# A change to a kernel

A Trainium2 kernel in Tile for eight cores. Each change is traced through the code before it is run; then its result is given, and at the end why.

## The inputs

From the reference program:

~~~python
kernel_name = 'mk_adaln_d1_jaxref_r4_47b42b'
~~~

The reference program's inputs, by name, type and shape, before any split over the cores:

~~~text
L0_attn_input_: bfloat16 [4, 512, 512]
L0_attn_in_proj_w: bfloat16 [3136, 512]
L0_attn_conv1d_weight: bfloat16 [2048, 1, 4]
L0_attn_conv1d_bias: bfloat16 [2048]
L0_attn_z_bias: bfloat16 [1024]
L0_attn_D: bfloat16 [64]
L0_attn_out_proj_w: bfloat16 [512, 1024]
L0_ffn_weight: bfloat16 [512, 512]
L0_ffn_bias: bfloat16 [512]
L0_c: bfloat16 [4, 512]
L0_wmod: bfloat16 [512, 3072]
~~~

## The kernel

This version passes the check below.

~~~python
import numpy as np
import ml_dtypes
import concourse.bass as bass
import concourse.tile as tile
from concourse import mybir
from concourse.libnrt import ArmIdentity
from concourse.kernels.custom_comms.operand import get_peer_info
F32 = mybir.dt.float32
BF = mybir.dt.bfloat16
AF = mybir.ActivationFunctionType
OP = mybir.AluOpType
ET = mybir.EngineType
NARMS = 128
BIG = 1.0e30
def input_shard_spec():
    ab = ("core_a", "core_b")
    return {
        "L0_attn_input_": (ab, None, None),
        "L0_c": (ab, None),
    }
I32 = mybir.dt.int32
def _consts():
    bf = ml_dtypes.bfloat16
    i = np.arange(128)
    same = (i[:, None] // 64) == (i[None, :] // 64)
    tri = ((i[:, None] <= i[None, :]) & same).astype(np.float32)
    striu = ((i[:, None] > i[None, :]) & same).astype(np.float32)
    ind = np.zeros((128, 2, 128), np.float32)
    ind[:64, 0, :] = 1.0
    ind[64:, 1, :] = 1.0
    f32c = np.concatenate([tri, striu, ind.reshape(128, 256)], axis=1)
    ohe = np.zeros((64, 4, 128), np.float32)
    for g in range(4):
        for m in range(128):
            ohe[(m // 16) * 4 + g, g, m] = -1.0
            ohe[32 + (m // 16) * 4 + g, g, m] = -1.0
    roh = np.zeros((16, 8, 64), np.float32)
    for r in range(16):
        roh[r, r % 8, :] = 1.0
    lc = np.zeros((68, 2, 64), np.float32)
    for k in range(64):
        lc[k, :, k + 1:] = 0.0
        for z in range(64):
            if z > k:
                lc[k, :, z] = -BIG
    for cp in range(2):
        for hl in range(2):
            lc[64 + cp * 2 + hl, cp, :] = -1.0
    roh = np.repeat(roh[:, :, None, :], 16, axis=2)
    return f32c.astype(bf), ohe.reshape(64, 512).astype(bf), roh.reshape(16, 8192).astype(bf), lc.reshape(68, 128).astype(bf)
def kernel(tc, ins, outs):
    nc = tc.nc
    x_d = ins["L0_attn_input_"]
    w_d = ins["L0_attn_in_proj_w"]
    cw_d = ins["L0_attn_conv1d_weight"]
    cb_d = ins["L0_attn_conv1d_bias"]
    zb_d = ins["L0_attn_z_bias"]
    D_d = ins["L0_attn_D"]
    wo_d = ins["L0_attn_out_proj_w"]
    wf_d = ins["L0_ffn_weight"]
    fb_d = ins["L0_ffn_bias"]
    c_d = ins["L0_c"]
    wm_d = ins["L0_wmod"]
    out_d = outs[0]
    f32c_np, ohe_np, roh_np, lc_np = _consts()
    f32c_d = nc.inline_tensor(f32c_np)
    ohe_d = nc.inline_tensor(ohe_np)
    roh_d = nc.inline_tensor(roh_np)
    lc_d = nc.inline_tensor(lc_np)
    scr = nc.dram_tensor("s_scr", (64, 512), BF)
    par_s = nc.sync.partition_id() % 2
    par_g = nc.gpsimd.partition_id() % 2
    par_p = nc.tensor.partition_id() % 2
    ds = bass.ds
    arms = [ArmIdentity(k, n=NARMS) for k in range(NARMS)]
    by_logical = {a.logical: a for a in arms}
    groups = [list(range(8))]
    def peer(arm, r):
        base = arm.logical - arm.logical % 8
        return get_peer_info(arm.pa, by_logical[base + r].pa)
    from contextlib import ExitStack
    with ExitStack() as es:
        sb = es.enter_context(tc.sbuf_pool(name="sb", bufs=1))
        wk = es.enter_context(tc.sbuf_pool(name="wk", bufs=2))
        ek = es.enter_context(tc.sbuf_pool(name="ek", bufs=5))
        el = es.enter_context(tc.sbuf_pool(name="el", bufs=8))
        ps = es.enter_context(tc.psum_pool(name="ps", bufs=8))
        rg = sb.tile([128, 2, 4, 128], BF, name="rg")
        fin = sb.tile([128, 8, 2, 512], BF, name="fin")
        cc = es.enter_context(tc.collective(replica_groups=groups, shared_outs=[rg[:], fin[:]], sems=5))
        es.enter_context(tc.manual_schedule(engines={ET.PE, ET.Activation, ET.DVE, ET.SP, ET.Pool}))
        def pf(name):
            return ps.tile([128, 512], F32, name=name, tag="b")
        def pb(name):
            return ps.tile([128, 1024], BF, name=name, tag="b")
        V, A, G = nc.vector, nc.scalar, nc.gpsimd
        x = sb.tile([128, 4, 512], BF, name="x", tag="m_x")
        x_v = x_d[0].rearrange("(t p) d -> p t d", p=128)
        cT = sb.tile([128, 4], BF, name="cT")
        A.dma_start(out=cT[:], in_=c_d[0].rearrange("(k p) -> p k", p=128))
        nc.sync.dma_start(out=x[:, 0:2], in_=x_v[:, 0:2])
        nc.sync.dma_start(out=x[:, 2:4], in_=x_v[:, 2:4])
        wn = sb.tile([128, 12, 512], BF, name="wn", tag="m_wn")
        wdt = sb.tile([32, 512], BF, name="wdt")
        def wload(dst, base, blocks, step):
            nc.sync.dma_start(
                out=dst,
                in_=w_d[ds(base + par_s * step, blocks * 128), :].rearrange("(b p) d -> p b d", p=128),
            )
        wm1 = sb.tile([128, 4, 1024], BF, name="wm1", tag="m_w1")
        wm_v = wm_d.rearrange("(k p) e -> p k e", p=128)
        nc.sync.dma_start(out=wm1[:, 0:2], in_=wm_v[:, 0:2, 0:1024])
        nc.sync.dma_start(out=wm1[:, 2:4], in_=wm_v[:, 2:4, 0:1024])
        wload(wn[:, 4:6, :], 1024, 2, 256)
        wload(wn[:, 6:8, :], 1536, 2, 256)
        nc.sync.dma_start(out=wdt[:], in_=w_d[ds(3072 + par_s * 32, 32), :])
        cw = sb.tile([128, 8, 4], BF, name="cw")
        cbt = sb.tile([128, 8], BF, name="cbt")
        zbt = sb.tile([128, 4], BF, name="zbt")
        regions = ((0, 4, 0, 512), (4, 2, 1024, 256), (6, 2, 1536, 256))
        for (o, n, base, step) in regions:
            nc.sync.dma_start(out=cbt[:, o:o + n],
                              in_=cb_d[ds(base + par_s * step, n * 128)].rearrange("(b p) -> p b", p=128))
        f32c = sb.tile([128, 512], BF, name="f32c")
        nc.sync.dma_start(out=f32c[:], in_=f32c_d[:, :])
        tri = f32c[:, 0:128]
        striu = f32c[:, 128:256]
        wload(wn[:, 0:4, :], 0, 4, 512)
        wload(wn[:, 8:12, :], 2048, 4, 512)
        R = sb.tile([84, 8, 16, 64], BF, name="R")
        L = sb.tile([84, 16, 128], BF, name="L")
        nc.sync.dma_start(out=R[68:84].rearrange("p h a s -> p (h a s)"), in_=roh_d[:, :])
        nc.sync.dma_start(out=L[0:68], in_=lc_d[:, :].unsqueeze(1).to_broadcast([68, 16, 128]))
        ohe_t = sb.tile([64, 4, 128], BF, name="ohe")
        nc.sync.dma_start(out=ohe_t[:].rearrange("p g m -> p (g m)"), in_=ohe_d[:, :])
        ident = sb.tile([128, 128], BF, name="ident")
        G.memset(ident[:], 1.0)
        G.affine_select(out=ident[:], in_=ident[:], pattern=[[-1, 128]], compare_op=OP.is_equal,
                        fill=0.0, base=0, channel_multiplier=1)
        eps = sb.tile([128, 1], F32, name="eps")
        dmy = sb.tile([128, 1], F32, name="dmy")
        G.memset(eps[:], 1e-5)
        for (o, n, base, step) in regions:
            G.dma_start(out=cw[:, o:o + n, :],
                        in_=cw_d[ds(base + par_g * step, n * 128), 0, :].rearrange("(b p) k -> p b k", p=128))
        raw = sb.tile([128, 8, 515], BF, name="raw", tag="m_raw")
        G.memset(raw[:, :, 0:3], 0.0)
        dg = sb.tile([128, 12, 128], BF, name="dg")
        DGI = {5: 0, 7: 1, 3: 2}
        VCONV = (4, 6, 0)
        SCONV = (1, 2)
        def rfill(a):
            G.tensor_copy(out=R[0:64, a:a + 4].rearrange("k h a s -> k (h a) s"),
                          in_=ident[0:64, 0:64].unsqueeze(1).to_broadcast([64, 64, 64]))
        rfill(0)
        cwf = sb.tile([128, 8, 4], F32, name="cwf")
        G.tensor_copy(out=cwf[:], in_=cw[:])
        cbf = sb.tile([128, 8], F32, name="cbf")
        G.tensor_copy(out=cbf[:], in_=cbt[:])
        rfill(4)
        G.dma_start(out=zbt[:], in_=zb_d[ds(par_g * 512, 512)].rearrange("(b p) -> p b", p=128))
        Db = sb.tile([128, 32], BF, name="Db")
        G.dma_start(out=Db[:], in_=D_d[ds(par_g * 32, 32)].partition_broadcast(128))
        fbt = sb.tile([128, 4], BF, name="fbt")
        G.dma_start(out=fbt[:], in_=fb_d[:].rearrange("(b p) -> p b", p=128))
        for o in (5, 7, 3):
            G.affine_select(
                out=dg[:, DGI[o] * 4:DGI[o] * 4 + 4, :],
                in_=cw[:, o:o + 1, :].rearrange("p b k -> p (b k)").unsqueeze(2).to_broadcast([128, 4, 128]),
                pattern=[[0, 4], [-1, 128]], compare_op=OP.is_equal, fill=0.0, base=0,
                channel_multiplier=1,
            )
        zbf = sb.tile([128, 4], F32, name="zbf")
        G.tensor_copy(out=zbf[:], in_=zbt[:])
        Xp = sb.tile([128, 4, 16, 64], BF, name="Xp")
        wmg = sb.tile([128, 4, 1024], BF, name="wmg", tag="m_g")
        won = sb.tile([128, 2, 4, 512], BF, name="won")
        wo_v = wo_d.rearrange("(b p) e -> p b e", p=128)
        wfn = sb.tile([128, 4, 512], BF, name="wfn")
        xm = sb.tile([128, 2, 512], BF, name="xm")
        def wg(i):
            nc.sync.dma_start(out=wmg[:, :, i * 512:(i + 1) * 512], in_=wm_v[:, :, 1024 + i * 1536:1536 + i * 1536])
        def late1():
            nc.sync.dma_start(out=wfn[:], in_=wf_d.rearrange("(b p) e -> p b e", p=128))
            nc.sync.dma_start(out=won[:, 0], in_=wo_v[:, :, ds(par_s * 512, 512)])
        def late2():
            nc.sync.dma_start(out=won[:, 1], in_=wo_v[:, :, ds((1 - par_s) * 512, 512)])
            for r in range(2):
                nc.sync.dma_start(out=xm[:, r, :], in_=x_d[0, ds(r * 256 + par_s * 128, 128), :])
        scT = sb.tile([128, 4], BF, name="scT")
        A.activation(out=scT[:], in_=cT[:], func=AF.Silu)
        def warm(n, w=128):
            junk = pf("junk")
            for _ in range(n):
                nc.tensor.matmul(junk[:, 0:w], lhsT=ident[:], rhs=ident[:, 0:w], start=True, stop=True)
        A.activation(out=dmy[:], in_=eps[:], func=AF.Sqrt)
        st1 = sb.tile([128, 4, 6], F32, name="st1")
        mv1 = sb.tile([128, 4, 2], F32, name="mv1")
        sd1 = sb.tile([128, 4], F32, name="sd1")
        rs1 = sb.tile([128, 4], F32, name="rs1")
        nm1 = sb.tile([128, 1], F32, name="nm1")
        xn = sb.tile([128, 4, 512], BF, name="xn", tag="m_xn")
        def xnorm(t):
            V.tensor_scalar(out=xn[:, t, :], in0=x[:, t, :], scalar1=mv1[:, t, 0:1], scalar2=rs1[:, t:t + 1],
                            op0=OP.subtract, op1=OP.mult)
        for tp in range(2):
            for t in (2 * tp, 2 * tp + 1):
                V.bn_stats(out=st1[:, t, :], in_=x[:, t, :])
            if tp == 1:
                V.reciprocal(out=rs1[:, 0:2], in_=sd1[:, 0:2])
            for t in (2 * tp, 2 * tp + 1):
                V.bn_aggr(out=mv1[:, t, :], in_=st1[:, t, :])
            A.activation(out=sd1[:, 2 * tp:2 * tp + 2], in_=mv1[:, 2 * tp:2 * tp + 2, 1], func=AF.Sqrt, bias=eps[:])
        V.scalar_tensor_tensor(out=nm1[:], in0=mv1[:, 1, 0:1], scalar=-1.0, in1=rs1[:, 1:2], op0=OP.mult, op1=OP.mult)
        xnorm(0)
        A.activation(out=xn[:, 1, :], in_=x[:, 1, :], func=AF.Identity, scale=rs1[:, 1:2], bias=nm1[:])
        V.reciprocal(out=rs1[:, 2:4], in_=sd1[:, 2:4])
        xnorm(2)
        xnorm(3)
        def evac(eng, out, in_):
            if eng is A:
                A.copy(out=out, in_=in_)
            else:
                V.tensor_copy(out=out, in_=in_)
        WT = sb.tile([128, 4, 1536], BF, name="WT")
        wtd = sb.tile([128, 4, 32], BF, name="wtd")
        def wtrans(bp, eng):
            tps = pb("wtps")
            v = tps[:].rearrange("p (b k q) -> p b k q", b=2, k=4)
            for b2 in range(2):
                for k in range(4):
                    nc.tensor.transpose(v[:, b2, k, :], wn[:, bp * 2 + b2, k * 128:(k + 1) * 128], ident[:])
            if eng is None:
                return v
            evac(eng, WT[:, :, bp * 256:(bp + 1) * 256].rearrange("p k (b q) -> p b k q", b=2), v)
        def wdt_trans():
            tpd = pb("wtps")
            vd = tpd[:, 0:128].rearrange("p (k q) -> p k q", k=4)
            for k in range(4):
                nc.tensor.transpose(vd[:, k, :], wdt[:, k * 128:(k + 1) * 128], ident[0:32, 0:32])
            A.copy(out=wtd[:], in_=vd)
        mps = pf("mps")
        def mods1(ks):
            for k in ks:
                for j in range(8):
                    nc.tensor.matmul(mps[:, j:j + 1], lhsT=wm1[:, k, j * 128:(j + 1) * 128], rhs=scT[:, k:k + 1],
                                     start=(k == 0 and j == 0), stop=(k == 3), skip_group_check=True)
        jk = pf("junk")
        nc.tensor.matmul(jk[0:64, 0:64], lhsT=ident[:, ds(par_p, 64)], rhs=ident[:, 0:64], start=True, stop=True)
        warm(104, 48)
        mods1((0, 1))
        warm(10)
        def hot(n):
            junk = pf("junk")
            for _ in range(n):
                nc.tensor.matmul(junk[:], lhsT=ident[:], rhs=WT[:, 0, 0:512], start=True, stop=True)
        hv = []
        def htrans(tp):
            tps = pb("hps")
            v = tps[:].rearrange("p (t k q) -> p t k q", t=2, k=4)
            hv.append(v)
            for t2 in range(2):
                for k in range(4):
                    nc.tensor.transpose(v[:, t2, k, :], xn[:, tp * 2 + t2, k * 128:(k + 1) * 128], ident[:])
        htrans(0)
        mods1((2, 3))
        htrans(1)
        mod1 = sb.tile([128, 8], F32, name="mod1")
        V.tensor_copy(out=mod1[:, 0:4], in_=mps[:, 0:4])
        V.tensor_scalar(out=mod1[:, 4:8], in0=mps[:, 4:8], scalar1=1.0, scalar2=None, op0=OP.add)
        hT = sb.tile([128, 4, 512], BF, name="hT", tag="m_h")
        for tp in range(2):
            for k in range(4):
                o = hT[:, k, tp * 256:(tp + 1) * 256].rearrange("p (t q) -> p t q", t=2)
                if tp == 1 and k < 3:
                    A.activation(out=o, in_=hv[tp][:, :, k, :], func=AF.Identity, scale=mod1[:, 4 + k:5 + k],
                                 bias=mod1[:, k:k + 1])
                else:
                    V.tensor_scalar(out=o, in0=hv[tp][:, :, k, :], scalar1=mod1[:, 4 + k:5 + k],
                                    scalar2=mod1[:, k:k + 1], op0=OP.mult, op1=OP.add)
        warm(6)
        wdt_trans()
        wtrans(2, V)
        wt3 = wtrans(3, None)
        dt = sb.tile([128, 4, 32], F32, name="dt")
        dtf = dt[:].rearrange("p t h -> p (t h)")
        def dtcalc():
            dps = pf("dps")
            dpv = dps[:, 0:128].rearrange("p (t h) -> p t h", t=4)
            for t in range(4):
                for k in range(4):
                    nc.tensor.matmul(dpv[:, t, :], lhsT=hT[:, k, t * 128:(t + 1) * 128], rhs=wtd[:, k, :],
                                     start=(k == 0), stop=(k == 3))
            A.activation(out=dtf, in_=dps[:, 0:128], func=AF.Softplus)
            A.activation(out=dmy[:], in_=eps[:], func=AF.Exp)
        vacc = {}
        cv = sb.tile([128, 8, 512], BF, name="cv")
        zs = sb.tile([128, 4, 512], BF, name="zs")
        bs = cv[:, 4:6, :]
        cs = cv[:, 6:8, :]
        pj = {}
        def proj(e):
            pj[e] = p1 = pf("p1")
            for k in range(4):
                nc.tensor.matmul(p1[:], lhsT=WT[:, k, e * 128:(e + 1) * 128], rhs=hT[:, k, :], start=(k == 0), stop=(k == 3))
        def take(e):
            p1 = pj[e]
            if e >= 8:
                A.activation(out=zs[:, e - 8, :], in_=p1[:], func=AF.Silu, bias=zbf[:, e - 8:e - 7])
            elif e in VCONV:
                acc = ek.tile([128, 512], F32, name="acc")
                A.activation(out=acc[:], in_=p1[:], func=AF.Identity, scale=cwf[:, e, 3:4], bias=cbf[:, e:e + 1])
                vacc[e] = acc
            else:
                A.copy(out=raw[:, e, 3:515], in_=p1[:])
        def vconv(e):
            if e in SCONV:
                acc = vacc[e] = ek.tile([128, 512], F32, name="acc")
                V.tensor_scalar(out=acc[:], in0=raw[:, e, 3:515], scalar1=cwf[:, e, 3:4], scalar2=cbf[:, e:e + 1],
                                op0=OP.mult, op1=OP.add)
                for k in (0, 1, 2):
                    V.scalar_tensor_tensor(out=acc[:], in0=raw[:, e, k:k + 512], scalar=cwf[:, e, k:k + 1],
                                           in1=acc[:], op0=OP.mult, op1=OP.add)
                return
            acc = vacc[e]
            for d in (1, 2, 3):
                V.scalar_tensor_tensor(out=acc[:, d:512], in0=pj[e][:, 0:512 - d], scalar=cwf[:, e, 3 - d:4 - d],
                                       in1=acc[:, d:512], op0=OP.mult, op1=OP.add)
        def conv(e):
            pj[e] = p2 = pf("p2")
            for k in range(4):
                nc.tensor.matmul(p2[:], lhsT=dg[:, DGI[e] * 4 + k, :], rhs=raw[:, e, k:k + 512], start=(k == 0), stop=(k == 3))
        def silu(e):
            if e in vacc:
                A.activation(out=cv[:, e, :], in_=vacc[e][:], func=AF.Silu)
            else:
                A.activation(out=cv[:, e, :], in_=pj[e][:], func=AF.Silu, bias=cbf[:, e:e + 1])
        dt2 = sb.tile([128, 2, 4, 2, 8, 4], BF, name="dt2")
        ST = sb.tile([64, 512], BF, name="ST")
        dec = sb.tile([128, 2, 4, 2, 8], F32, name="dec")
        decs = sb.tile([128, 4, 32], BF, name="decs")
        rdt = sb.tile([128, 4, 32], F32, name="rdt")
        def dup():
            dv = dt[:].rearrange("p t (g h) -> p t h g", g=4)
            for a in range(2):
                V.tensor_copy(out=dt2[:, 0, :, a], in_=dv)
            for a in range(2):
                V.tensor_tensor(out=dt2[:, 1, :, a], in0=dv, in1=dt2[:, 0, :, a], op=OP.subtract)
        def cums():
            sps = pf("sps")
            for t in range(4):
                for z in range(2):
                    nc.tensor.matmul(sps[0:64, t * 128:(t + 1) * 128],
                                     lhsT=dt2[:, z, t].rearrange("p a h g -> p (a h g)"), rhs=tri,
                                     start=(z == 0), stop=(z == 1))
            V.tensor_copy(out=ST[:], in_=sps[0:64, :])
            V.tensor_tensor(out=ST[32:64, :], in0=sps[32:64, :], in1=ST[32:64, :], op=OP.subtract)
            nc.sync.dma_start(out=scr[:, :], in_=ST[:])
            wg(0)
            nc.sync.dma_start(out=L[68:84].rearrange("p a z -> p (a z)"),
                              in_=scr[:, :].rearrange("(a g) t -> a (g t)", g=4))
            for cp in range(2):
                nc.sync.dma_start(
                    out=R[64 + cp * 2:66 + cp * 2].rearrange("o h a s -> o (h a) s"),
                    in_=bass.AP(tensor=scr, offset=cp * 64, ap=[[16384, 2], [128, 128], [1, 64]]))
            wg(1)
            late1()
        tps_ = []
        def totals():
            tp_ = pf("tot")
            tps_.append(tp_)
            dtr = [dt2[:, z, :, 0].rearrange("p t h g -> p t g h") for z in range(2)]
            tv = tp_[:, 0:256].rearrange("p (c n) -> p c n", c=2)
            for cp in range(2):
                for z in range(2):
                    nc.tensor.matmul(tv[:, cp, :], lhsT=f32c[:, 256 + cp * 128:384 + cp * 128], rhs=dtr[z],
                                     start=(z == 0), stop=(z == 1))
            for z in range(2):
                nc.tensor.matmul(tp_[:, 256:384], lhsT=striu, rhs=dtr[z], start=(z == 0), stop=(z == 1))
            for g2 in range(2):
                for cp in range(2):
                    src = tv[g2 * 64:(g2 + 1) * 64, cp, :].rearrange("p (t a b h) -> p t a b h", t=4, a=2, b=2)
                    A.activation(out=dec[g2 * 64:(g2 + 1) * 64, cp], in_=src[:, :, :, g2, :], func=AF.Exp, scale=-1.0)
            A.activation(out=decs[:].rearrange("p t h -> p (t h)"), in_=tp_[:, 256:384], func=AF.Exp, scale=-1.0)
        dx = sb.tile([128, 4, 512], BF, name="dx", tag="m_x")
        def dexp():
            G.memset(Xp[:].rearrange("p t h (b q) -> p (t h) b q", q=16)[:, :, 1:3, :], 0.0)
            G.tensor_copy(out=dx[:].rearrange("p t (h q) -> p (t h) q", q=16),
                          in_=decs[:].rearrange("p t h -> p (t h)").unsqueeze(2).to_broadcast([128, 128, 16]))
        def recip():
            V.reciprocal(out=rdt[:], in_=dt[:])
            V.tensor_tensor(out=rdt[:], in0=rdt[:], in1=Db[:].unsqueeze(1).to_broadcast([128, 4, 32]), op=OP.mult)
        E = sb.tile([128, 4, 512], BF, name="E", tag="m_xn")
        XX = sb.tile([128, 2, 4, 512], BF, name="XX", tag="m_g")
        Xs = XX[:, 0]
        Xd = XX[:, 1]
        Bt = sb.tile([128, 4, 256], BF, name="Bt")
        xps = {}
        def xbp(t):
            xp = xps[t] = pb("xp")
            for j in range(6):
                nc.tensor.transpose(xp[:, j * 128:(j + 1) * 128], cv[:, j, t * 128:(t + 1) * 128], ident[:])
            xq = xp[:, 0:512].rearrange("p (h a q) -> p h a q", a=2, q=16)
            pq = Xp[:, t].rearrange("p h (b q) -> p h b q", q=16)[:, :, 0:4:3, :]
            V.tensor_copy(out=pq, in_=xq)
            A.copy(out=Bt[:, t, :], in_=xp[:, 512:768])
        def xs(t):
            pq = Xp[:, t].rearrange("p h (b q) -> p h b q", q=16)[:, :, 0:4:3, :]
            V.tensor_tensor(out=Xs[:, t, :].rearrange("p (h a q) -> p h a q", a=2, q=16), in0=pq,
                            in1=dx[:, t, :].rearrange("p (h a q) -> p h a q", a=2, q=16), op=OP.mult)
        dr_ = sb.tile([128, 4, 512], BF, name="dr_")
        def rexp():
            G.tensor_copy(out=dr_[:].rearrange("p t (h q) -> p (t h) q", q=16),
                          in_=rdt[:].rearrange("p t h -> p (t h)").unsqueeze(2).to_broadcast([128, 128, 16]))
        def xd(t, eng=None):
            pq = Xp[:, t].rearrange("p h (b q) -> p h b q", q=16)
            (eng or V).tensor_tensor(out=Xd[:, t, :].rearrange("p (h a q) -> p h a q", a=2, q=16), in0=pq[:, :, 0:4:3, :],
                                     in1=dr_[:, t, :].rearrange("p (h a q) -> p h a q", a=2, q=16), op=OP.mult)
        Gs = sb.tile([128, 4, 4, 64], BF, name="Gs")
        def gmat():
            gp = [pf("gp") for _ in range(2)]
            for t in range(4):
                for cp in range(2):
                    tk = slice(t * 128 + cp * 64, t * 128 + cp * 64 + 64)
                    for a in range(2):
                        for g2 in range(2):
                            o = (t * 2 + a) * 64
                            nc.tensor.matmul(gp[g2][cp * 64:(cp + 1) * 64, o:o + 64],
                                             lhsT=bs[g2 * 64:(g2 + 1) * 64, a, tk], rhs=cs[g2 * 64:(g2 + 1) * 64, a, tk],
                                             start=True, stop=True)
            for g2 in range(2):
                A.copy(out=Gs[:].rearrange("p t (a b) s -> p t a b s", b=2)[:, :, :, g2, :],
                       in_=gp[g2][:].rearrange("p (t a s) -> p t a s", t=4, a=2))
        def expand():
            for g in range(4):
                ep = pf("ep")
                nc.tensor.matmul(ep[:], lhsT=ohe_t[:, g, :], rhs=ST[:], start=True, stop=True)
                A.activation(out=E[:, g, :], in_=ep[:], func=AF.Exp)
        mod2 = sb.tile([128, 8], F32, name="mod2")
        gfb = sb.tile([128, 4], BF, name="gfb")
        am = sb.tile([128, 4], F32, name="am")
        agb = sb.tile([128, 4], F32, name="agb")
        bw = wfn
        WoT = sb.tile([128, 8, 512], BF, name="WoT", tag="m_w1")
        bwT = sb.tile([128, 4, 512], BF, name="bwT", tag="m_h")
        gate = sb.tile([128, 8], F32, name="gate")
        sgn = sb.tile([128, 8], F32, name="sgn")
        dga = sb.tile([128, 4, 128], BF, name="dga")
        dgb = sb.tile([128, 4, 128], BF, name="dgb")
        def modsg():
            mg = pf("mg")
            for k in range(4):
                for j in range(8):
                    nc.tensor.matmul(mg[:, j:j + 1], lhsT=wmg[:, k, j * 128:(j + 1) * 128], rhs=scT[:, k:k + 1],
                                     start=(k == 0 and j == 0), stop=(k == 3), skip_group_check=True)
            V.tensor_copy(out=gate[:], in_=mg[:, 0:8])
            G.tensor_scalar(out=sgn[:], in0=gate[:], scalar1=0.0, scalar2=2.0, op0=OP.is_ge, op1=OP.mult)
            G.tensor_scalar(out=sgn[:], in0=sgn[:], scalar1=1.0, scalar2=None, op0=OP.subtract)
            G.tensor_tensor(out=gate[:], in0=gate[:], in1=sgn[:], op=OP.mult)
            G.tensor_scalar(out=gate[:], in0=gate[:], scalar1=0.25, scalar2=None, op0=OP.max)
            G.tensor_tensor(out=gate[:], in0=gate[:], in1=sgn[:], op=OP.mult)
            G.tensor_tensor(out=gfb[:], in0=gate[:, 4:8], in1=fbt[:], op=OP.mult)
        def gdiag():
            for b in range(4):
                G.tensor_scalar(out=dga[:, b, :], in0=ident[:], scalar1=gate[:, b:b + 1], scalar2=None, op0=OP.mult)
        wm_ = []
        def late3():
            wmb = sb.tile([128, 4, 1024], BF, name="wmb", tag="m_raw")
            nc.sync.dma_start(out=wmb[:], in_=wm_v[:, :, 1536:2560])
            wm_.append(wmb)
        def modsb():
            wmb = wm_[0]
            mb = pf("mb")
            for k in range(4):
                for j in range(8):
                    nc.tensor.matmul(mb[:, j:j + 1], lhsT=wmb[:, k, j * 128:(j + 1) * 128], rhs=scT[:, k:k + 1],
                                     start=(k == 0 and j == 0), stop=(k == 3), skip_group_check=True)
            wm_.append(mb)
        def modsb2():
            mb = wm_[1]
            V.tensor_copy(out=mod2[:, 0:4], in_=mb[:, 0:4])
            V.tensor_scalar(out=mod2[:, 4:8], in0=mb[:, 4:8], scalar1=1.0, scalar2=None, op0=OP.add)
        def absmean(b):
            V.tensor_reduce(out=am[:, b:b + 1], in_=wfn[:, b, :], axis=mybir.AxisListType.X, op=OP.add, apply_absolute_value=True)
        def bdiag():
            G.tensor_tensor(out=agb[:], in0=am[:], in1=gate[:, 4:8], op=OP.mult)
            G.tensor_scalar(out=agb[:], in0=agb[:], scalar1=1.0 / 256.0, scalar2=None, op0=OP.mult)
        def bdiag2():
            for b in range(4):
                V.tensor_scalar(out=dgb[:, b, :], in0=ident[:], scalar1=agb[:, b:b + 1], scalar2=None, op0=OP.mult)
        def bsign():
            V.tensor_scalar(out=bw[:], in0=wfn[:], scalar1=0.0, scalar2=0.5, op0=OP.is_ge, op1=OP.subtract)
        def wo_trans(j, eng):
            tps = pf("wtf")
            for b in range(4):
                nc.tensor.matmul(tps[:, b * 128:(b + 1) * 128], lhsT=won[:, j // 4, b, (j % 4) * 128:(j % 4 + 1) * 128],
                                 rhs=dga[:, b, :], start=True, stop=True)
            evac(eng, WoT[:, j, :], tps[:])
        def bw_trans(j, eng):
            tps = pf("wtf")
            for b in range(4):
                nc.tensor.matmul(tps[:, b * 128:(b + 1) * 128], lhsT=bw[:, b, j * 128:(j + 1) * 128],
                                 rhs=dgb[:, b, :], start=True, stop=True)
            evac(eng, bwT[:, j, :], tps[:])
        gts = [sb.tile([128, 2, 4, 128], BF, name=f"gt{r}") for r in range(2)]
        oc = fin[:, 0]
        S = [sb.tile([128, 2, 128], BF, name=f"S{c}") for c in range(8)]
        G.memset(S[0][:], 0.0)
        Ms = {}
        NV = 0
        eLs = {}
        def delta(t, after=None):
            for g in range(4):
                if after and g in after:
                    evac_s(after[g])
                dl = pf("dl")
                nc.tensor.matmul(dl[:], lhsT=L[:, g * 4 + t, :], rhs=R[:, :, g * 4 + t, :], start=True, stop=True)
                eL = eLs[t, g] = el.tile([128, 8, 64], BF, name="eL")
                A.activation(out=eL[:].rearrange("p h s -> p (h s)"), in_=dl[:], func=AF.Exp)
        def mmul(t, gs=(0, 1, 2, 3), eng=None):
            if t > 3:
                return
            if t not in Ms:
                Ms[t] = wk.tile([128, 4, 8, 64], BF, name="M")
            for g in gs:
                (eng or V).tensor_tensor(out=Ms[t][:, g], in0=eLs[t, g][:],
                                in1=Gs[:, t, g, :].unsqueeze(1).to_broadcast([128, 8, 64]), op=OP.mult)
        sps_ = {}
        def states(c):
            t, cp = c // 2, c % 2
            sp = pf("sp")
            spv = sps_[c] = sp[:, 0:256].rearrange("p (a q) -> p a q", a=2)
            for g in range(4):
                g2, a = g % 2, g // 2
                nc.tensor.matmul(spv[g2 * 64:(g2 + 1) * 64, a, :],
                                 lhsT=Bt[cp * 64:(cp + 1) * 64, t, g * 64:(g + 1) * 64],
                                 rhs=Xs[cp * 64:(cp + 1) * 64, t, g * 128:(g + 1) * 128],
                                 start=True, stop=True)
            if c == 0:
                A.copy(out=S[1][:], in_=spv)
            elif c < 5:
                evac_s(c)
        def evac_s(c):
            se = sb.tile([128, 2, 128], F32, name=f"se{c}")
            A.copy(out=se[:], in_=sps_[c])
            sps_[c] = se[:]
        def chain(c):
            if c == 0:
                return
            t, cp = c // 2, c % 2
            tm = wk.tile([128, 2, 128], F32, name="tm")
            eng = V if c < NV else G
            eng.tensor_tensor(
                out=tm[:].rearrange("p a (h q) -> p (a h) q", q=16),
                in0=S[c][:].rearrange("p a (h q) -> p (a h) q", q=16),
                in1=dec[:, cp, t].rearrange("p a h -> p (a h)").unsqueeze(2).to_broadcast([128, 16, 16]),
                op=OP.mult)
            eng.tensor_tensor(out=S[c + 1][:], in0=tm[:], in1=sps_[c], op=OP.add)
        yys = {}
        def yoff(t):
            yo = [pf("yo") for _ in range(2)]
            for cp in range(2):
                c = 2 * t + cp
                tk = slice(c * 64, c * 64 + 64)
                for g in range(4):
                    g2, a = g % 2, g // 2
                    o = (cp * 2 + a) * 64
                    nc.tensor.matmul(yo[g2][:, o:o + 64], lhsT=S[c][g2 * 64:(g2 + 1) * 64, a, :],
                                     rhs=cs[g2 * 64:(g2 + 1) * 64, a, tk], start=True, stop=True)
            yys[t] = [yo]
        def ydiag(t, fill=0):
            M = Ms[t]
            yd = [pf("yd") for _ in range(2)]
            for cp in range(2):
                for g in range(4):
                    nc.tensor.matmul(yd[cp][:, g * 64:(g + 1) * 64], lhsT=Xd[:, t, g * 128:(g + 1) * 128],
                                     rhs=ident[:, cp * 64:(cp + 1) * 64], start=(g == 0), stop=False, skip_group_check=True)
            for _ in range(fill):
                nc.tensor.matmul(yd[1][:, 256:512], lhsT=ident[:], rhs=WT[:, 0, 0:256], start=False, stop=True,
                                 skip_group_check=True)
            for g in range(4):
                for a in range(2):
                    for j in range(4):
                        h = g * 8 + j * 2 + a
                        for cp in range(2):
                            nc.tensor.matmul(
                                yd[cp][32 * j:32 * j + 32, g * 64:(g + 1) * 64],
                                lhsT=Xp[cp * 64:(cp + 1) * 64, t, h // 2, a * 32:a * 32 + 32],
                                rhs=M[cp * 64:(cp + 1) * 64, g, j * 2 + a, :],
                                start=False, stop=(g == 3 and a == 1), skip_group_check=True)
            yys[t].append(yd)
        t12 = {}
        def gate1(t):
            yo = yys[t][0]
            t1 = wk.tile([128, 4, 2, 64], F32, name="t1")
            t12[t] = t1
            for g2 in range(2):
                V.tensor_tensor(
                    out=t1[:].rearrange("p (a b) c s -> p a b c s", b=2)[:, :, g2],
                    in0=yo[g2][:, 0:256].rearrange("p (c a s) -> p a c s", c=2, a=2),
                    in1=E[:, g2::2, t * 128:(t + 1) * 128].rearrange("p a (c s) -> p a c s", c=2),
                    op=OP.mult)
        def gate2(t):
            yd = yys[t][1]
            t1 = t12[t]
            t2 = wk.tile([128, 4, 128], BF, name="t2")
            t12[t] = t2
            for cp in range(2):
                V.tensor_tensor(out=t2[:, :, cp * 64:(cp + 1) * 64], in0=t1[:, :, cp, :],
                                in1=yd[cp][:, 0:256].rearrange("p (g s) -> p g s", g=4), op=OP.add)
        def gate3(t):
            V.tensor_tensor(out=gts[t // 2][:, t % 2], in0=t12[t][:], in1=zs[:, :, t * 128:(t + 1) * 128], op=OP.mult)
        def exchange(r):
            for arm in tc.SwitchCoreId([ET.Pool], n=NARMS):
                me = arm.logical % 8
                p = peer(arm, me ^ 1)
                cc.remote_dma(rg[:, r], gts[r][:, 1 - me % 2], remote_sem=cc.sems[r],
                              pid=p.peer_pid, routing_id=p.peer_routing_id, dma_engine_mask=p.peer_dma_mask)
            cc.wait_inc(cc.sems[r], 16, acquire=[rg[:, r]])
        ops = {}
        HF = (slice(0, 256), slice(256, 512))
        def outproj(r, part):
            if part == 0:
                ops[r] = [pf("op") for _ in range(2)]
                for hf in range(2):
                    nc.tensor.matmul(ops[r][hf][:, 0:256], lhsT=ident[:], rhs=xm[:, r, HF[hf]], start=True, stop=False,
                                     skip_group_check=True)
                    for j in range(4):
                        nc.tensor.matmul(ops[r][hf][:, 0:256], lhsT=gts[r][:, ds(par_p, 1), j, :].rearrange("p a q -> p (a q)"),
                                         rhs=WoT[:, j, HF[hf]], start=False, stop=False, skip_group_check=True)
            else:
                for hf in range(2):
                    for j in range(4):
                        nc.tensor.matmul(ops[r][hf][:, 0:256], lhsT=rg[:, r, j, :], rhs=WoT[:, 4 + j, HF[hf]], start=False,
                                         stop=True, skip_group_check=True)
        tl = {}
        def presqrt():
            A.activation(out=dmy[:], in_=eps[:], func=AF.Sqrt)
        def stats(r):
            st = sb.tile([128, 2, 6], F32, name=f"st2{r}")
            mv = sb.tile([128, 2], F32, name=f"mv2{r}")
            ve = sb.tile([128, 1], F32, name=f"ve{r}")
            rs = sb.tile([128, 1], F32, name=f"rs{r}")
            nm = sb.tile([128, 1], F32, name=f"nm{r}")
            dr = sb.tile([128, 128], BF, name=f"dr{r}")
            xc = wk.tile([128, 512], BF, name="xc")
            for hf in range(2):
                V.bn_stats(out=st[:, hf, :], in_=ops[r][hf][:, 0:256])
            V.bn_aggr(out=mv[:], in_=st[:])
            A.activation(out=ve[:], in_=mv[:, 1:2], func=AF.Sqrt, bias=eps[:])
            V.tensor_scalar(out=nm[:], in0=mv[:, 0:1], scalar1=-1.0, scalar2=None, op0=OP.mult)
            V.tensor_scalar(out=xc[:, 0:256], in0=ops[r][0][:, 0:256], scalar1=mv[:, 0:1], scalar2=None, op0=OP.subtract)
            A.activation(out=xc[:, 256:512], in_=ops[r][1][:, 0:256], func=AF.Identity, bias=nm[:])
            V.reciprocal(out=rs[:], in_=ve[:])
            V.tensor_scalar(out=dr[:], in0=ident[:], scalar1=rs[:], scalar2=None, op0=OP.mult)
            tl[r] = (xc, dr)
        def normT(r):
            xc, dr = tl[r]
            h2 = wk.tile([128, 4, 128], BF, name="h2")
            for k in (0, 2, 1, 3):
                hp = ops[r][k // 2][:, 256 + (k % 2) * 128:384 + (k % 2) * 128]
                nc.tensor.matmul(hp, lhsT=xc[:, k * 128:(k + 1) * 128], rhs=dr[:], start=False, stop=True,
                                 skip_group_check=True)
            for k in (0, 2, 1, 3):
                hp = ops[r][k // 2][:, 256 + (k % 2) * 128:384 + (k % 2) * 128]
                if k < 2:
                    V.tensor_scalar(out=h2[:, k, :], in0=hp, scalar1=mod2[:, 4 + k:5 + k], scalar2=mod2[:, k:k + 1],
                                    op0=OP.mult, op1=OP.add)
                else:
                    A.activation(out=h2[:, k, :], in_=hp, func=AF.Identity, scale=mod2[:, 4 + k:5 + k],
                                 bias=mod2[:, k:k + 1])
            tl[r] = h2
        def ffn_const(r):
            for b in range(4):
                nc.tensor.matmul(ops[r][b // 2][:, (b % 2) * 128:(b % 2 + 1) * 128],
                                 lhsT=gfb[:, b:b + 1].to_broadcast([128, 128]), rhs=ident[:], start=False, stop=False,
                                 skip_group_check=True)
        def ffn(r):
            h2 = tl[r]
            for hf in range(2):
                c0 = hf * 256
                op = ops[r][hf]
                for k in (0, 2, 1, 3):
                    nc.tensor.matmul(op[:, 0:256], lhsT=h2[:, k, :], rhs=bwT[:, k, HF[hf]], start=False,
                                     stop=True, skip_group_check=True)
        def ffn_out(r, engs):
            for hf in range(2):
                evac(engs[hf], oc[:, r, HF[hf]], ops[r][hf][:, 0:256])
        out_v = out_d.rearrange("b (r q p) e -> r q p b e", r=2, q=2, p=128)
        def gather(r, parts):
            for arm in tc.SwitchCoreId([ET.Pool, ET.SP], n=NARMS):
                me = arm.logical % 8
                for (n, c0, c1) in parts:
                    if me == 0:
                        cc.wait_inc(cc.sems[n], 80, acquire=[fin[:, 1:8, r, c0:c1]])
                        for q in (1, 0):
                            nc.sync.dma_start(out=out_v[r, q, :, :, c0:c1], in_=fin[:, q::2, r, c0:c1])
                    else:
                        p = peer(arm, 0)
                        cc.remote_dma(fin[:, me, r, c0:c1], oc[:, r, c0:c1], remote_sem=cc.sems[n],
                                      pid=p.peer_pid, routing_id=p.peer_routing_id, dma_engine_mask=p.peer_dma_mask)
        dtcalc()
        dup()
        proj(4)
        take(4)
        cums()
        evac(A, WT[:, :, 768:1024].rearrange("p k (b q) -> p b k q", b=2), wt3)
        totals()
        proj(5)
        vconv(4)
        take(5)
        late2()
        wtrans(0, A)
        proj(6)
        take(6)
        vconv(6)
        wtrans(1, A)
        proj(7)
        take(7)
        proj(0)
        take(0)
        expand()
        vconv(0)
        proj(1)
        take(1)
        delta(0)
        recip()
        dexp()
        proj(2)
        take(2)
        vconv(1)
        proj(3)
        take(3)
        wtrans(4, V)
        rexp()
        modsg()
        gdiag()
        vconv(2)
        wtrans(5, V)
        absmean(0)
        conv(5)
        conv(3)
        conv(7)
        silu(4)
        silu(0)
        silu(5)
        silu(1)
        silu(3)
        silu(2)
        late3()
        proj(8)
        silu(6)
        silu(7)
        xbp(0)
        xbp(1)
        xd(0, G)
        proj(9)
        xs(0)
        states(0)
        states(1)
        chain(1)
        xs(1)
        absmean(1)
        absmean(2)
        gmat()
        states(2)
        states(3)
        chain(2)
        xd(1, G)
        chain(3)
        take(8)
        xbp(2)
        xbp(3)
        take(9)
        proj(10)
        xs(2)
        xs(3)
        take(10)
        proj(11)
        states(4)
        take(11)
        states(5)
        states(6)
        chain(4)
        xd(2, G)
        mmul(0)
        yoff(0)
        ydiag(0, 5)
        delta(1, {2: 5, 3: 6})
        gate1(0)
        absmean(3)
        gate2(0)
        bsign()
        gate3(0)
        chain(5)
        chain(6)
        yoff(1)
        delta(2)
        mmul(1)
        ydiag(1, 2)
        gate1(1)
        wo_trans(0, A)
        wo_trans(1, A)
        delta(3)
        gate2(1)
        gate3(1)
        exchange(0)
        mmul(2, (3,), G)
        mmul(2, (0, 1, 2))
        xd(3, G)
        mmul(3, (0,), G)
        bdiag()
        yoff(2)
        gate1(2)
        ydiag(2)
        wo_trans(2, A)
        wo_trans(3, A)
        yoff(3)
        mmul(3, (1,))
        gate2(2)
        gate3(2)
        mmul(3, (2, 3))
        wo_trans(4, A)
        wo_trans(5, A)
        gate1(3)
        wo_trans(6, A)
        wo_trans(7, A)
        ydiag(3)
        outproj(0, 0)
        presqrt()
        gate2(3)
        gate3(3)
        exchange(1)
        bdiag2()
        outproj(0, 1)
        bw_trans(0, A)
        stats(0)
        bw_trans(1, A)
        bw_trans(2, A)
        bw_trans(3, V)
        modsb()
        modsb2()
        ffn_const(0)
        normT(0)
        outproj(1, 0)
        ffn(0)
        ffn_out(0, (V, A))
        gather(0, ((2, 0, 512),))
        outproj(1, 1)
        stats(1)
        hot(4)
        ffn_const(1)
        normT(1)
        warm(6)
        ffn(1)
        ffn_out(1, (V, A))
        gather(1, ((3, 0, 256), (4, 256, 512)))
~~~

## The check

Each version is built for the chip and then run in the instruction-level simulator with its race detector on. The run must end, and the outputs must be finite and agree with the reference within bounds. A version can fail by a data race, a semaphore race, a deadlock, NaN or inf, wrong values, a read of memory that it has not written, or a refusal by the build. The simulator fills memory that was never written with NaN and refuses most reads of bytes that still belong to an earlier tile. Tile gives a tile its slot at its first write; tiles of one tag take their slots in the order in which the code first writes them, while other ready work may be reordered; a deadlock over slots is found when the kernel is built. The race detector takes semaphore waits and drains, with what follows from them, as order. Queue order serves between TensorE's matmuls and transposes, except in the row-tile case below; on another engine it does not order a compute instruction's write after an earlier compute instruction's read, whatever the distance. It also counts as data races, when nothing orders them, two engines on one PSUM bank and 32-partition quadrant, reads included; two matmuls from different row tiles of one tiling mode into one bank and quadrant; and two Pool instructions in which different Q7 cores both read or both write the same 16 partitions, the cores being counted from each operand's start partition. A wait on an engine's compute instruction covers its earlier compute instructions. Most reads of SBUF or PSUM bytes last written under another tensor's name are refused, padding included.

## Change 1, to the kernel above

~~~diff
--- before.py
+++ after.py
@@ -71,6 +71,8 @@
     par_s = nc.sync.partition_id() % 2
     par_g = nc.gpsimd.partition_id() % 2
     par_p = nc.tensor.partition_id() % 2
+    quad_s = nc.sync.partition_id() // 2
+    quad_v = nc.vector.partition_id() // 2
     ds = bass.ds
     arms = [ArmIdentity(k, n=NARMS) for k in range(NARMS)]
     by_logical = {a.logical: a for a in arms}
@@ -87,7 +89,8 @@
         ps = es.enter_context(tc.psum_pool(name="ps", bufs=8))
         rg = sb.tile([128, 2, 4, 128], BF, name="rg")
         fin = sb.tile([128, 8, 2, 512], BF, name="fin")
-        cc = es.enter_context(tc.collective(replica_groups=groups, shared_outs=[rg[:], fin[:]], sems=5))
+        WX = sb.tile([128, 4, 2, 4, 128], BF, name="WX")
+        cc = es.enter_context(tc.collective(replica_groups=groups, shared_outs=[rg[:], fin[:], WX[:]], sems=6))
         es.enter_context(tc.manual_schedule(engines={ET.PE, ET.Activation, ET.DVE, ET.SP, ET.Pool}))
         def pf(name):
             return ps.tile([128, 512], F32, name=name, tag="b")
@@ -100,7 +103,8 @@
         A.dma_start(out=cT[:], in_=c_d[0].rearrange("(k p) -> p k", p=128))
         nc.sync.dma_start(out=x[:, 0:2], in_=x_v[:, 0:2])
         nc.sync.dma_start(out=x[:, 2:4], in_=x_v[:, 2:4])
-        wn = sb.tile([128, 12, 512], BF, name="wn", tag="m_wn")
+        wn = sb.tile([128, 4, 512], BF, name="wn", tag="m_wn")
+        wq = sb.tile([128, 2, 512], BF, name="wq")
         wdt = sb.tile([32, 512], BF, name="wdt")
         def wload(dst, base, blocks, step):
             nc.sync.dma_start(
@@ -111,8 +115,10 @@
         wm_v = wm_d.rearrange("(k p) e -> p k e", p=128)
         nc.sync.dma_start(out=wm1[:, 0:2], in_=wm_v[:, 0:2, 0:1024])
         nc.sync.dma_start(out=wm1[:, 2:4], in_=wm_v[:, 2:4, 0:1024])
-        wload(wn[:, 4:6, :], 1024, 2, 256)
-        wload(wn[:, 6:8, :], 1536, 2, 256)
+        wload(wn[:, 0:2, :], 1024, 2, 256)
+        for z in range(2):
+            nc.sync.dma_start(out=wq[:, z, :], in_=w_d[ds(2048 * z + par_s * 512 + quad_s * 128, 128), :])
+        wload(wn[:, 2:4, :], 1536, 2, 256)
         nc.sync.dma_start(out=wdt[:], in_=w_d[ds(3072 + par_s * 32, 32), :])
         cw = sb.tile([128, 8, 4], BF, name="cw")
         cbt = sb.tile([128, 8], BF, name="cbt")
@@ -125,14 +131,17 @@
         nc.sync.dma_start(out=f32c[:], in_=f32c_d[:, :])
         tri = f32c[:, 0:128]
         striu = f32c[:, 128:256]
-        wload(wn[:, 0:4, :], 0, 4, 512)
-        wload(wn[:, 8:12, :], 2048, 4, 512)
         R = sb.tile([84, 8, 16, 64], BF, name="R")
         L = sb.tile([84, 16, 128], BF, name="L")
         nc.sync.dma_start(out=R[68:84].rearrange("p h a s -> p (h a s)"), in_=roh_d[:, :])
         nc.sync.dma_start(out=L[0:68], in_=lc_d[:, :].unsqueeze(1).to_broadcast([68, 16, 128]))
         ohe_t = sb.tile([64, 4, 128], BF, name="ohe")
         nc.sync.dma_start(out=ohe_t[:].rearrange("p g m -> p (g m)"), in_=ohe_d[:, :])
+        nc.sync.dma_start(out=zbt[:], in_=zb_d[ds(par_s * 512, 512)].rearrange("(b p) -> p b", p=128))
+        Db = sb.tile([128, 32], BF, name="Db")
+        nc.sync.dma_start(out=Db[:], in_=D_d[ds(par_s * 32, 32)].partition_broadcast(128))
+        fbt = sb.tile([128, 4], BF, name="fbt")
+        nc.sync.dma_start(out=fbt[:], in_=fb_d[:].rearrange("(b p) -> p b", p=128))
         ident = sb.tile([128, 128], BF, name="ident")
         G.memset(ident[:], 1.0)
         G.affine_select(out=ident[:], in_=ident[:], pattern=[[-1, 128]], compare_op=OP.is_equal,
@@ -157,12 +166,6 @@
         G.tensor_copy(out=cwf[:], in_=cw[:])
         cbf = sb.tile([128, 8], F32, name="cbf")
         G.tensor_copy(out=cbf[:], in_=cbt[:])
-        rfill(4)
-        G.dma_start(out=zbt[:], in_=zb_d[ds(par_g * 512, 512)].rearrange("(b p) -> p b", p=128))
-        Db = sb.tile([128, 32], BF, name="Db")
-        G.dma_start(out=Db[:], in_=D_d[ds(par_g * 32, 32)].partition_broadcast(128))
-        fbt = sb.tile([128, 4], BF, name="fbt")
-        G.dma_start(out=fbt[:], in_=fb_d[:].rearrange("(b p) -> p b", p=128))
         for o in (5, 7, 3):
             G.affine_select(
                 out=dg[:, DGI[o] * 4:DGI[o] * 4 + 4, :],
@@ -171,7 +174,6 @@
                 channel_multiplier=1,
             )
         zbf = sb.tile([128, 4], F32, name="zbf")
-        G.tensor_copy(out=zbf[:], in_=zbt[:])
         Xp = sb.tile([128, 4, 16, 64], BF, name="Xp")
         wmg = sb.tile([128, 4, 1024], BF, name="wmg", tag="m_g")
         won = sb.tile([128, 2, 4, 512], BF, name="won")
@@ -222,7 +224,7 @@
                 A.copy(out=out, in_=in_)
             else:
                 V.tensor_copy(out=out, in_=in_)
-        WT = sb.tile([128, 4, 1536], BF, name="WT")
+        WT = sb.tile([128, 4, 512], BF, name="WT")
         wtd = sb.tile([128, 4, 32], BF, name="wtd")
         def wtrans(bp, eng):
             tps = pb("wtps")
@@ -233,6 +235,25 @@
             if eng is None:
                 return v
             evac(eng, WT[:, :, bp * 256:(bp + 1) * 256].rearrange("p k (b q) -> p b k q", b=2), v)
+        def share_trans():
+            tps = pb("wtps")
+            v = tps[:].rearrange("p (z k q) -> p z k q", z=2, k=4)
+            for z in range(2):
+                for k in range(4):
+                    nc.tensor.transpose(v[:, z, k, :], wq[:, z, k * 128:(k + 1) * 128], ident[:])
+            return tps
+        def share_send(tps):
+            V.tensor_copy(out=WX[:, ds(quad_v, 1)].rearrange("p o z k q -> p (o z k q)"), in_=tps[:])
+            for arm in tc.SwitchCoreId([ET.Pool], n=NARMS):
+                me = arm.logical % 8
+                for d in (2, 4, 6):
+                    p = peer(arm, me ^ d)
+                    cc.remote_dma(WX[:, me // 2], WX[:, me // 2], remote_sem=cc.sems[5],
+                                  pid=p.peer_pid, routing_id=p.peer_routing_id, dma_engine_mask=p.peer_dma_mask)
+            rfill(4)
+            G.tensor_copy(out=zbf[:], in_=zbt[:])
+        def share_recv():
+            cc.wait_inc(cc.sems[5], 48, acquire=[WX[:]])
         def wdt_trans():
             tpd = pb("wtps")
             vd = tpd[:, 0:128].rearrange("p (k q) -> p k q", k=4)
@@ -279,9 +300,9 @@
                     V.tensor_scalar(out=o, in0=hv[tp][:, :, k, :], scalar1=mod1[:, 4 + k:5 + k],
                                     scalar2=mod1[:, k:k + 1], op0=OP.mult, op1=OP.add)
         warm(6)
+        wtrans(0, V)
         wdt_trans()
-        wtrans(2, V)
-        wt3 = wtrans(3, None)
+        shr = share_trans()
         dt = sb.tile([128, 4, 32], F32, name="dt")
         dtf = dt[:].rearrange("p t h -> p (t h)")
         def dtcalc():
@@ -302,7 +323,13 @@
         def proj(e):
             pj[e] = p1 = pf("p1")
             for k in range(4):
-                nc.tensor.matmul(p1[:], lhsT=WT[:, k, e * 128:(e + 1) * 128], rhs=hT[:, k, :], start=(k == 0), stop=(k == 3))
+                if e >= 8:
+                    w = WX[:, e - 8, 1, k, :]
+                elif e < 4:
+                    w = WX[:, e, 0, k, :]
+                else:
+                    w = WT[:, k, (e - 4) * 128:(e - 3) * 128]
+                nc.tensor.matmul(p1[:], lhsT=w, rhs=hT[:, k, :], start=(k == 0), stop=(k == 3))
         def take(e):
             p1 = pj[e]
             if e >= 8:
@@ -700,23 +727,24 @@
                         cc.remote_dma(fin[:, me, r, c0:c1], oc[:, r, c0:c1], remote_sem=cc.sems[n],
                                       pid=p.peer_pid, routing_id=p.peer_routing_id, dma_engine_mask=p.peer_dma_mask)
         dtcalc()
+        share_send(shr)
         dup()
         proj(4)
         take(4)
         cums()
-        evac(A, WT[:, :, 768:1024].rearrange("p k (b q) -> p b k q", b=2), wt3)
+        wt3 = wtrans(1, None)
+        evac(A, WT[:, :, 256:512].rearrange("p k (b q) -> p b k q", b=2), wt3)
         totals()
         proj(5)
         vconv(4)
         take(5)
         late2()
-        wtrans(0, A)
         proj(6)
         take(6)
         vconv(6)
-        wtrans(1, A)
         proj(7)
         take(7)
+        share_recv()
         proj(0)
         take(0)
         expand()
@@ -731,12 +759,10 @@
         vconv(1)
         proj(3)
         take(3)
-        wtrans(4, V)
         rexp()
         modsg()
         gdiag()
         vconv(2)
-        wtrans(5, V)
         absmean(0)
         conv(5)
         conv(3)
~~~

### Trace

1. Diff in order:
 - `quad_s`, `quad_v` are new core registers on SP and DVE.
 - `WX` `[128,4,2,4,128]` BF joins `shared_outs`; `sems` goes from 5 to 6.
 - `wn` shrinks to 4 blocks; `wq` holds 2 blocks; their loads change.
 - `zbt`, `Db`, `fbt` loads move from Pool to SP.
 - `rfill(4)` and the `zbf` copy move into `share_send`.
 - `WT` shrinks to 512 columns.
 - `share_trans`, `share_send`, `share_recv` are new and use one PSUM slot of tag `b` and `cc.sems[5]`.
 - `proj` picks its weights from `WX` or `WT`.
 - The main sequence drops `wtrans(0..1, A)`, `wtrans(4)` and `wtrans(5)`, and reindexes the rest.

2. Weight rows. `wq[:, z]` loads `2048 * z + par_s * 512 + quad_s * 128`. For core 5 (parity 1, quad 2), z=0 gives row 768, which is x block 2 of parity 1 (512 + 2*128). For z=1 it gives 2816, which is z block 2 (2048+512+256). The old loads put these in blocks `e=2` and `e=10`. `proj(2)` now reads `WX[:, 2, 0, k, :]` and `proj(10)` reads `WX[:, 2, 1, k, :]`, so the mapping holds.

3. Kept weights. `wn[:, 0:2]` carries base 1024 (e=4,5) and `wn[:, 2:4]` base 1536 (e=6,7). `wtrans(0, V)` fills `WT` columns 0:256, and the evac of `wt3` fills 256:512. `proj(4)` reads 0:128, `proj(5)` 128:256, `proj(6)` 256:384 and `proj(7)` 384:512. `hot` reads `WT[:, 0, 0:512]`, and the `ydiag` fill reads 0:256. All are written first.

4. Space. Per partition, `wn` loses 8192 bytes, `wq` adds 2048, `WT` loses 8192 and `WX` adds 8192. The total falls by 6144 bytes.

5. Moved loads. Is `zbf` written before `take(8)`? `G.tensor_copy(out=zbf[:], in_=zbt[:])` now sits in `share_send`, called right after `dtcalc()`, and its SP load is earlier still. `Db` is read in `recip()` and `fbt` in `modsg()`, both later. `rfill(4)` writes `R[0:64, 4:8]` before `delta(0)` reads it. Nothing is read before it is written.

6. New operands. The DVE copy goes from PSUM (BF, 1024 elements, one 2 KiB bank) to SBUF `WX`, legal for that engine. The transposes write BF with even runs of 128, which the Trainium skill on PSUM allows, since every pair is an aligned word. `quad_v` is not bounded with a `%`; it is in range 0..3 when `partition_id()` runs 0..7. The builder's treatment of its bound is not printed.

7. PSUM slots. From `share_trans` on, the live tiles are the share bank, `dps`, `p1(4)`, `sps`, `wt3`, `tot` and `p1(5)`. The share bank is released by the first DVE instruction of `share_send`, ahead of `dup()`. That is at most seven, below eight, and later code only lost tiles. No slot cycle appears.

8. Does the send see finished data? `WX[:, me // 2]` is written by DVE and read by Pool's `cc.remote_dma` under the same tile, so a dependency stands. Each core writes its own quad, and peers `me ^ 2`, `me ^ 4`, `me ^ 6` write the three others. For core 5 the senders are 7, 1 and 3, filling quads 3, 0 and 1. These are disjoint from quad 2, and the names agree.

9. Semaphore count. `cc.wait_inc(cc.sems[5], 48, acquire=[WX[:]])` assumes 3 senders at 16 each. Does the passing code support 16 per sender? `exchange` waits 16 for the one peer `me ^ 1`, so distance 1 gives 16. `gather` has seven senders (`me` 1 to 7) into core 0, each with one `cc.remote_dma` on `cc.sems[n]`. It waits `80`, not 112.

10. That disagreement has to be resolved. If all seven gave 16, a wait for 80 could pass with two transfers outstanding on `fin[:, 1:8, r, c0:c1]`, a race the passing version would show. So the seven increments sum to 80. The calls pass `dma_engine_mask=p.peer_dma_mask`, which depends on the peer. The Trainium skill's page on DMA says that a semaphore counts the engines taking part, so a narrower mask can give a smaller count. How `remote_dma` counts under a mask is in a helper not printed.

11. With masks of 16 or 8 engines, a + b = 7 and 16a + 8b = 80 give a = 3, b = 4. The Trainium skill's overview puts two dies on a chip with four cores each. From core 0, cores 1, 2, 3 are on one die (3*16 = 48) and cores 4, 5, 6, 7 on the other (4*8 = 32), and 48 + 32 = 80. The fit is exact.

12. Apply it to the share. Distance 2 stays on the die: 16. Distances 4 and 6 cross: 8 each. The total per core is 16 + 8 + 8 = 32, for every `me`, since XOR with 4 always changes the half. The wait asks for 48. Could another split reach 48? With distances 1, 2, 4 and 6 at 16, the sum is already 64, leaving 16 for the three senders 3, 5 and 7. That is no equal split, and it would make distance 3 narrower than distance 2 in the same half. No sensible assignment gives 48.

13. Consequence. `cc.sems[5]` stops at 32. Pool stays in `share_recv()`, `proj(0)` on PE waits on the acquire of `WX`, and Pool's later `dexp` and `chain` never run. No other line increments `cc.sems[5]`. All eight cores stall alike.

14. Remaining place: the acquire of `WX[:]` also covers the local quad still being sent. Its ordering depends on how the collective tracks the send, which is not printed.

15. Weighing: layout, space, PSUM slots and operand rules close. The count of 48 against 32 arriving is met on every schedule and comes before any wrong output. The forecast is a hang at `share_recv`. The remaining doubt is that the increment rule is inferred from the constant 80.

Verdict before the run: it deadlocks (chance of passing: 9 in 100).

### Result

The version deadlocked.

~~~text
concourse.bass_interp.DeadlockException: Deadlock detected!
 Core 0 deadlocked waiting for Sem127 (PE_88), sem=243 is_ge 247 in instruction I-962
 Core 0 deadlocked waiting for Sem112 (Activation_88), sem=21 is_ge 22 in instruction I-975
 Core 6 dea
~~~

## Trying a fix

Step 12 found it: 32 likely arrives on `cc.sems[5]`, not 48. By recount PE has 243 instructions through `proj(7)` and 247 with `proj(0)`; Activation has 21 through `take(7)`, and `take(0)` is the 22nd. `proj(0)`, the first reader of `WX`, is stuck. The core 6 line is cut.

~~~diff
--- before.py
+++ after.py
@@ -254,5 +254,5 @@
             G.tensor_copy(out=zbf[:], in_=zbt[:])
         def share_recv():
-            cc.wait_inc(cc.sems[5], 48, acquire=[WX[:]])
+            cc.wait_inc(cc.sems[5], 32, acquire=[WX[:]])
         def wdt_trans():
             tpd = pb("wtps")
~~~

The constants 16 in `exchange` and 80 in `gather` fit 16 inside a half and 8 across, so each core gets 16 + 8 + 8 = 32, and a wait for 32 counts every increment. Should another split hold, the wait would race or hang again. The deadlock may also have hidden an ordering fault between the DVE write at `ds(quad_v, 1)` and the peers' writes into `WX`. The exact fit outweighs these doubts. Chance of passing: 80 in 100.

The patched version passed the check.

The run confirms that a wait for 32 ends without a reported race and gives right values; it does not show the split per sender, which rests on a helper that is not printed, and nothing was run on a chip. The patch cures the fault, gives up neither the share nor its overlap, and shows no other place to mend. The try calls `proj(0)` "the first reader of `WX`": the sends in `share_send` read it earlier, and `proj(0)` is the first reader after the wait is declared.

## Why change 1 failed

The rule that decides is that a wait for at least a count is met only if that many increments arrive, and 48 is above their sum. By a settled fact of the tools, `cc.wait_inc` as called here holds no engine itself, so the count falls on this core's later reads of `WX`. Before the change these weights came from local loads and transposes, with no peer's count to state.

A chip would likely hang too: the kernel itself passes `dma_engine_mask=p.peer_dma_mask`, though the helper that fills it is not printed.

The trace in hindsight. Steps 9 to 12 decided it, and the patched version settles the sum of 32, though not the split of 16, 8 and 8: fewer would hang the wait again, and a further increment that nothing orders would be reported as a race.

Step 13 is false in "Pool stays in `share_recv()`": the call executes nothing, and PE is what stops, at `proj(0)`. It is also false in saying that Pool's later `dexp` never runs: its inputs, `decs` among them, are produced before `proj(0)`, and nothing in it waits for that matmul. Step 15 repeats the first slip in "a hang at `share_recv`".

Step 10 draws too much from the page it cites: there a plain DMA's semaphore reaches 16 even when fewer engines take part, so the smaller count rests on the 80 alone. Step 11 rested on a fit to unprinted masks. In step 14's place, the local quad still being sent, the patched version raised nothing.

To carry over. When a change adds masked `cc.remote_dma` sends, take the expected total from what each sender adds, and check that rule against the passing waits in the same kernel, here 16 from one sender and 80 from seven, instead of assuming 16 each.
